# A change to a kernel

A Trainium2 kernel in Tile for eight cores. Each change is traced through the code before it is run; then its result is given, and at the end why.

## The inputs

From the reference program:

~~~python
kernel_name = 'mk_prb_d1_jaxref_r8_58dbd1'
~~~

The reference program's inputs, by name, type and shape, before any split over the cores:

~~~text
L0_attn_x: bfloat16 [16, 512, 128]
L0_attn_ln_g: bfloat16 [128]
L0_attn_ln_b: bfloat16 [128]
L0_attn_Wq: bfloat16 [128, 128]
L0_attn_bq: bfloat16 [128]
L0_attn_Wk: bfloat16 [128, 128]
L0_attn_bk: bfloat16 [128]
L0_attn_Wv: bfloat16 [128, 128]
L0_attn_bv: bfloat16 [128]
L0_ffn_router_w: bfloat16 [8, 128]
L0_ffn_expert_bias: bfloat16 [8]
L0_ffn_w1: bfloat16 [8, 256, 128]
L0_ffn_w3: bfloat16 [8, 256, 128]
L0_ffn_w2: bfloat16 [8, 128, 256]
L0_ffn_sw1: bfloat16 [2, 256, 128]
L0_ffn_sw3: bfloat16 [2, 256, 128]
L0_ffn_sw2: bfloat16 [2, 128, 256]
~~~

## The kernel

This version passes the check below. Parts that the changes do not touch are left out, as marked.

~~~python
import ml_dtypes
import numpy as np
from concourse import mybir
import concourse.bass as bass
F32 = mybir.dt.float32
BF = mybir.dt.bfloat16
I32 = mybir.dt.int32
U32 = mybir.dt.uint32
AF = mybir.ActivationFunctionType
ALU = mybir.AluOpType
AX = mybir.AxisListType
EPS = 1e-5
SHIFT = 60.0
SAFE_BOUND = 132.0
NT = 23
def input_shard_spec():
    return {"L0_attn_x": (("core_a", "core_b", "hbm"), None, None)}
def _consts():
    p = np.arange(128)
    ident = np.eye(128)
    blockones = (p[:, None] // 8 == np.arange(16)[None, :]).astype(np.float64)
    sel = np.zeros((128, 64))
# ... lines 23 to 25 left out
    before = (p[:, None] < p[None, :]).astype(np.float64)
    row = np.tile(p[None, :].astype(np.float64), (128, 1))
# ... lines 28 to 37 left out
    iota = np.tile(np.arange(8, dtype=np.float32)[None, :], (128, 1))
    e = np.arange(8)
    before8 = np.tile((e[None, :] < e[:, None]).astype(np.float32).reshape(1, 64), (128, 1))
    iota24 = np.tile(np.arange(24, dtype=np.float32)[None, :], (128, 1))
    fc = np.concatenate(
        [mk, iota, np.eye(128), spare, 1.0 - spare, before8, p[:, None], iota24], axis=1
    ).astype(np.float32)
    return bfc, fc
def kernel(tc, ins, outs):
# ... lines 47 to 52 left out
    xn_d = nc.dram_tensor("xn_dram", [1024, 128], BF)
    y_d = nc.dram_tensor("y_dram", [128 * NT, 128], F32)
    with tc.sbuf_pool(name="sb", bufs=1) as sb, tc.sbuf_pool(name="work", bufs=2) as wk, tc.sbuf_pool(
        name="pp", bufs=15
    ) as pp, tc.sbuf_pool(name="wp", bufs=4) as wpool, tc.sbuf_pool(name="gp", bufs=3) as gp, tc.psum_pool(name="psS", bufs=3) as psS, tc.psum_pool(name="psB", bufs=1) as psB:
        x_sb = sb.tile([128, 2, 4, 128], BF, name="x_sb")
        for b in range(2):
            nc.sync.dma_start(out=x_sb[:, b], in_=x[b].rearrange("(p j) d -> p j d", p=128))
        bfc = sb.tile([128, 976], BF, name="bfc")
        nc.scalar.dma_start(out=bfc[:, 0:208], in_=bfc_d[:, 0:208])
        fc = sb.tile([128, 237], F32, name="fc")
        ident, blk, sel = bfc[:, 0:128], bfc[:, 128:144], bfc[:, 144:208]
        before, row128 = bfc[:, 208:336], bfc[:, 336:464]
# ... lines 66 to 69 left out
        w1s = sb.tile([128, 4, 128], BF, name="w1s")
        w3s = sb.tile([128, 4, 128], BF, name="w3s")
        w2s = sb.tile([128, 2, 2, 128], BF, name="w2s")
        wcat = sb.tile([128, 3, 16, 128], BF, name="wcat")
        xg = sb.tile([128, 24, 128], BF, name="xg")
        w2r = xg[:, 0:16].rearrange("p (a e) d -> p a e d", a=2)
        wts = {}
        xrT = sb.tile([128, 2, 512], BF, name="xrT")
        wqkv = sb.tile([128, 3, 128], BF, name="wqkv")
        def tload(dst, src):
            nc.sync.dma_start(out=dst, in_=src, transpose=True)
# ... lines 81 to 86 left out
        def late_loads():
            tload(wcat[:, 0].rearrange("p t h -> p (t h)"), ins["L0_ffn_w1"].rearrange("e h d -> (e h) d"))
            tload(wcat[:, 1].rearrange("p t h -> p (t h)"), ins["L0_ffn_w3"].rearrange("e h d -> (e h) d"))
            tload(w2r.rearrange("p a e d -> p a (e d)"), ins["L0_ffn_w2"].rearrange("e d h -> (e d) h"))
            for a in range(2):
                nc.sync.dma_start(out=wcat[:, 2].rearrange("p (e a) d -> p a e d", a=2)[:, a], in_=w2r[:, a])
            nc.sync.dma_start(out=bfc[:, 464:976], in_=bfc_d[:, 464:976])
        def small_loads():
            tload(w3s[:].rearrange("p t h -> p (t h)"), ins["L0_ffn_sw3"].rearrange("e h d -> (e h) d"))
            tload(w2s[:].rearrange("p a e d -> p a (e d)"), ins["L0_ffn_sw2"].rearrange("e d h -> (e d) h"))
        vecs = sb.tile([128, 3], BF, name="vecs")
        for i, n in enumerate(("L0_attn_ln_g", "L0_attn_ln_b", "L0_attn_bq")):
            nc.gpsimd.dma_start(out=vecs[:, i : i + 1], in_=ins[n][:].rearrange("(p o) -> p o", o=1))
        bv = sb.tile([128, 128], BF, name="bv")
# ... lines 101 to 103 left out
        rw_n = sb.tile([8, 128], BF, name="rw_n")
        nc.gpsimd.dma_start(out=rw_n[:], in_=ins["L0_ffn_router_w"][:, :])
        eb = sb.tile([128, 8], BF, name="eb")
# ... lines 107 to 109 left out
        epsc = sb.tile([128, 1], F32, name="epsc")
        nc.vector.memset(epsc[:, 0:1], EPS)
        onesb = sb.tile([128, 128], BF, name="onesb")
        nc.vector.memset(onesb[:], 1.0)
        kg = sb.tile([128, 4, 2, 512], BF, name="kg")
        vp = sb.tile([128, 2, 4, 16, 32], BF, name="vp")
        def clear_v(b, eng):
            eng.memset(vp[:, b].rearrange("p k h c -> p (k h c)").bitcast(F32), 0.0)
            eng.memset(vp[:, b, :, :, 8:9], 1.0)
        clear_v(0, nc.vector)
        warm = sb.tile([128, 2], F32, name="warm")
        nc.scalar.activation(warm[:, 0:1], epsc[:, 0:1], AF.Sqrt)
        bc = lambda ap, sh: ap.to_broadcast(sh)
        mv = sb.tile([128, 2, 4, 2], F32, name="mv")
        rs = sb.tile([128, 2, 2, 4], F32, name="rs")
        xn = sb.tile([128, 2, 4, 128], BF, name="xn")
        xb = sb.tile([128, 2, 4, 128], BF, name="xb")
        xnT = sb.tile([128, 2, 512], BF, name="xnT")
        xaT = sb.tile([128, 2, 512], BF, name="xaT")
        sts = sb.tile([128, 2, 4, 6], F32, name="sts")
        def stat(b, j):
            nc.vector.bn_stats(sts[:, b, j], x_sb[:, b, j])
        def aggr(b, j):
            nc.vector.bn_aggr(mv[:, b, j], sts[:, b, j])
        ve = sb.tile([128, 2, 2, 4], F32, name="ve")
        mhalf = sb.tile([128, 8], F32, name="mhalf")
        nc.vector.memset(mhalf[:], -0.5)
        def var_eps(b, kind):
            if kind:
                nc.vector.tensor_scalar(ve[:, b, 1], mv[:, b, :, 1], 1.0 + EPS, EPS * EPS, ALU.mult, ALU.add)
            else:
                nc.vector.tensor_scalar(ve[:, b, 0], mv[:, b, :, 1], EPS, None, ALU.add)
        def rstd_pow(out_, in_):
            nc.gpsimd.tensor_tensor(out_, in_, mhalf[:, 0 : in_.shape[1]], ALU.pow)
        nmr = sb.tile([128, 2, 4], F32, name="nmr")
        def norm_rows(b, kind, js=range(4)):
            dst = (xn, xb)[kind]
            for j in js:
                rstd = rs[:, b, kind, j : j + 1]
                if b == 0:
                    nc.vector.tensor_scalar(
                        dst[:, b, j], x_sb[:, b, j], mv[:, b, j, 0:1], rstd, ALU.subtract, ALU.mult
                    )
                else:
                    nc.gpsimd.tensor_scalar(
                        dst[:, b, j], x_sb[:, b, j], rstd, nmr[:, kind, j : j + 1], ALU.mult, ALU.add
                    )
        tps = {}
        def norm_t(b, kind, tag):
            tp = tps[b, kind] = bank(tag, BF, "tp")
            for j in range(4):
                nc.tensor.transpose(tp[:, j * 128 : j * 128 + 128], (xn, xb)[kind][:, b, j], ident)
        def norm_evac(b, kind):
            if kind == 0:
                if b == 0:
                    nc.scalar.activation(xnT[:, b], tps[b, 0][:], AF.Copy)
                else:
                    nc.vector.tensor_copy(xnT[:, b], tps[b, 0][:])
            else:
                nc.vector.tensor_scalar(xaT[:, b], tps[b, 1][:], vecs[:, 0:1], vecs[:, 1:2], ALU.mult, ALU.add)
        def bank(tag, dtype=F32, name="bk"):
            return (psS if tag == "S" else psB).tile([128, 512], dtype, name=name, tag=tag)
        scr = sb.tile([128, 2048], BF, name="scr")
        ggs = sb.tile([128, 2, 4, 512], BF, name="ggs")
        th = scr[:].bitcast(F32).rearrange("p (a t) -> p a t", a=2)
        opened = []
        def open_gate(dst, hp, w):
            nc.scalar.activation(th[:, :, 0:w], hp[:, :, 0:w], AF.Tanh, scale=0.5)
            opened.append((dst, hp, w))
        def shut_gate():
            for dst, hp, w in opened:
                nc.vector.scalar_tensor_tensor(dst, th[:, :, 0:w], 1.0, hp[:, :, 0:w], ALU.add, ALU.mult)
            opened.clear()
        def shared_h1(b, pair):
            hp = psS.tile([128, 2, 512], F32, name="hp", tag="S")
            u = 2 * pair
            for i in range(2):
                nc.tensor.matmul(hp[:, i], lhsT=w1s[:, u + i], rhs=xnT[:, b], start=True, stop=True)
            if b == 0:
                nc.scalar.activation(ggs[:, b, u : u + 2], hp[:], AF.Silu)
            else:
                open_gate(ggs[:, b, u : u + 2], hp, 512)
        def shared_h3(b, u, tag):
            h3 = bank(tag, name="h3")
            nc.tensor.matmul(h3[:], lhsT=w3s[:, u], rhs=xnT[:, b], start=True, stop=True)
            nc.vector.tensor_tensor(ggs[:, b, u], h3[:], ggs[:, b, u], ALU.mult)
        base = sb.tile([128, 2, 4, 128], F32, name="base")
        def shared_w2(b, tag, qts=range(4)):
            fp = bank(tag, name="fp")
            for qt in qts:
                for u in range(4):
                    nc.tensor.matmul(
                        fp[:, qt * 128 : qt * 128 + 128],
                        lhsT=ggs[:, b, u, qt * 128 : qt * 128 + 128],
                        rhs=w2s[:, u % 2, u // 2],
                        start=(u == 0),
                        stop=(u == 3),
                    )
            bv_ = base[:, b].rearrange("p q d -> p (q d)")
            xv = x_sb[:, b].rearrange("p q d -> p (q d)")
            if b == 0:
                nc.vector.tensor_tensor(bv_, fp[:], xv, ALU.add)
            else:
                nc.vector.scalar_tensor_tensor(bv_, fp[:], 0.5, xv, ALU.mult, ALU.add)
        idx = sb.tile([128, 24], U32, name="idx")
        s_u = sb.tile([128, 2, 8], U32, name="s_u")
        wch = sb.tile([128, 2, 8], F32, name="wch")
        ek = sb.tile([1, 24], I32, name="ek")
        xgT, ggr = {}, {}
        gg1 = sb.tile([128, 2, 512], BF, name="gg1")
        ysb = sb.tile([128, 512], F32, name="ysb")
        yg = wcat[:, 0:2].rearrange("p m u d -> p (m u d)").bitcast(F32).rearrange("p (t c d) -> p t c d", t=8, c=2)
        def tiles(g):
            return range(4 * g, min(4 * g + 4, NT))
        def dispatch(g):
            for k in tiles(g):
                nc.gpsimd.indirect_dma_start(
                    out=xg[:, k],
                    out_offset=None,
                    in_=xn_d[:, :],
                    in_offset=bass.IndirectOffsetOnAxis(ap=idx[:, k : k + 1], axis=0),
                )
        def fetch(g):
            wts[g] = wpool.tile([128, 4, 3, 2, 128], BF, name="wt")
            for i, k in enumerate(tiles(g)):
                v = nc.values_load(
                    ek[0:1, k : k + 1],
                    engines=[mybir.EngineType.SP],
                    min_val=0,
                    max_val=14,
                    skip_runtime_bounds_check_because="clamped to 7 and doubled when computed",
                )
                nc.sync.dma_start(out=wts[g][:, i], in_=wcat[:, :, bass.ds(v, 2)])
        def turn(g):
            n = len(tiles(g))
            xgT[g] = gp.tile([128, 4, 128], BF, name="xgT")
            nc.sync.dma_start(
                out=xgT[g][:, 0:n], in_=xg[:, 4 * g : 4 * g + n].rearrange("p a d -> p (a d)"), transpose=True
            )
        def routed_h1(g):
            hp = psS.tile([128, 2, 512], F32, name="hp", tag="S")
            w = 128 * len(tiles(g))
            for h in range(2):
                for i, k in enumerate(tiles(g)):
                    nc.tensor.matmul(
                        hp[:, h, 128 * i : 128 * i + 128],
                        lhsT=wts[g][:, i, 0, h],
                        rhs=xgT[g][:, i],
                        start=True,
                        stop=True,
                    )
            ggr[g] = gg1
            open_gate(ggr[g][:, :, 0:w], hp, w)
        def routed_h3(g, h, tag):
            h3 = bank(tag, name="h3")
            w = 128 * len(tiles(g))
            for i, k in enumerate(tiles(g)):
                nc.tensor.matmul(
                    h3[:, 128 * i : 128 * i + 128], lhsT=wts[g][:, i, 1, h], rhs=xgT[g][:, i], start=True, stop=True
                )
            nc.vector.tensor_tensor(ggr[g][:, h, 0:w], h3[:, 0:w], ggr[g][:, h, 0:w], ALU.mult)
        def routed_w2(g, tag):
            yp = bank(tag, name="y")
            n = len(tiles(g))
            for i, k in enumerate(tiles(g)):
                for h in range(2):
                    nc.tensor.matmul(
                        yp[:, 128 * i : 128 * i + 128],
                        lhsT=ggr[g][:, h, 128 * i : 128 * i + 128],
                        rhs=wts[g][:, i, 2, h],
                        start=(h == 0),
                        stop=(h == 1),
                    )
            nc.vector.tensor_copy(ysb[:, 0 : 128 * n], yp[:, 0 : 128 * n])
            nc.sync.dma_start(
                out=y_d[512 * g : 512 * g + 128 * n, :].rearrange("(a p) d -> p a d", p=128),
                in_=ysb[:, 0 : 128 * n].rearrange("p (a d) -> p a d", d=128),
            )
        def collect(t):
            for c in range(2):
                nc.gpsimd.indirect_dma_start(
                    out=yg[:, t, c],
                    out_offset=None,
                    in_=y_d[:, :],
                    in_offset=bass.IndirectOffsetOnAxis(ap=s_u[:, c, t : t + 1], axis=0),
                )
        def combine(t):
            for c in range(2):
                bt = base[:, t // 4, t % 4]
                nc.vector.scalar_tensor_tensor(bt, yg[:, t, c], wch[:, c, t : t + 1], bt, ALU.mult, ALU.add)
        qT = sb.tile([128, 2, 512], BF, name="qT")
        qx = sb.tile([128, 3, 2, 512], BF, name="qx")
        kT = sb.tile([128, 2, 512], BF, name="kT")
        kc = sb.tile([128, 2, 512], BF, name="kc")
        nkb = sb.tile([128, 2], F32, name="nkb")
        def QG(g, b, cols, r):
            return qT[r, b, cols] if g == 0 else qx[r, g - 1, b, cols]
        ps = {}
        bqs = sb.tile([128, 1], F32, name="bqs")
        def q_part(b, tag):
            pq = bank(tag, name="pq")
            nc.tensor.matmul(pq[:], lhsT=wqkv[:, 0], rhs=xaT[:, b], start=True, stop=True)
            ps["q", b] = pq
        def q_evac(b):
            if b == 0:
                nc.scalar.activation(qT[:, b], ps["q", b][:], AF.Identity, bias=bqs[:], scale=8.0**-0.5)
            else:
                nc.vector.tensor_scalar(qT[:, b], ps["q", b][:], vecs[:, 2:3], 8.0**-0.5, ALU.add, ALU.mult)
        def q_copies(b):
            nc.sync.dma_start(out=qx[:, :, b], in_=qT[:, b].unsqueeze(1).to_broadcast([128, 3, 512]))
        def k_part(b, tag):
            pk = bank(tag, name="pk")
            nc.tensor.matmul(pk[:], lhsT=wqkv[:, 1], rhs=xaT[:, b], start=True, stop=True)
            ps["k", b] = pk
        def k_evac(b):
            nc.vector.tensor_scalar(
                kT[:, b], ps["k", b][:], 1.0, 0.0, ALU.mult, ALU.add, accum_out=nkb[:, b : b + 1]
            )
            nc.vector.tensor_scalar(nkb[:, b : b + 1], nkb[:, b : b + 1], -1.0 / 512, None, ALU.mult)
        def k_centre(b):
            eng = nc.vector
            eng.tensor_scalar(kc[:, b], kT[:, b], 1.0, nkb[:, b : b + 1], ALU.mult, ALU.add)
        def k_mask(b, gs):
            for g in gs:
                if b or g == 0:
                    nc.vector.tensor_scalar(
                        kg[:, g, b], kT[:, b], nkb[:, b : b + 1], kmask[:, g : g + 1], ALU.add, ALU.mult
                    )
                else:
                    nc.gpsimd.tensor_scalar(kg[:, g, b], kc[:, b], kmask[:, g : g + 1], 0.0, ALU.mult, ALU.add)
        def v_part(b, tag):
            pv = psB.tile([128, 4, 128], F32, name="pv", tag=tag)
            for kt in range(4):
                nc.tensor.matmul(
                    pv[:, kt], lhsT=xaT[:, b, kt * 128 : kt * 128 + 128], rhs=wqkv[:, 2], start=True, stop=True
                )
            ps["v", b] = pv
        def v_evac(b):
            nc.vector.tensor_tensor(
                vp[:, b, :, :, 0:8],
                ps["v", b][:].rearrange("p k (h d) -> p k h d", d=8),
                bc(bv[:].rearrange("p (h d) -> p h d", d=8).unsqueeze(1), [128, 4, 16, 8]),
                ALU.add,
            )
        rt = {}
        def router_a(tag):
            rp = bank(tag, BF, "rp")
            nc.tensor.transpose(rp[:, 0:8], rw_n[:], ident[0:8, 0:8])
            rt["rwT"] = sb.tile([128, 8], BF, name="rwT")
            nc.vector.tensor_copy(rt["rwT"][:], rp[:, 0:8])
        def router_mm(tag):
            rwT = rt["rwT"]
            lp = rt["lp"] = psB.tile([128, 9, 8], F32, name="lp", tag=tag)
            for t in range(8):
                lhs = xrT[:, t // 4].rearrange("d (p j) -> d j p", j=4)[:, t % 4]
                nc.tensor.matmul(lp[:, t], lhsT=lhs, rhs=rwT[:], start=True, stop=True)
            nc.tensor.matmul(lp[:, 8], lhsT=onesb[:], rhs=rwT[:], start=True, stop=True)
        def router_steps():
            lp = rt["lp"]
            S = [128, 8, 8]
            ls = sb.tile([128, 9, 8], F32, name="ls")
            nc.vector.tensor_copy(ls[:], lp[:])
            yield
            lg = sb.tile(S, F32, name="lg")
            t1 = sb.tile(S, F32, name="t1")
# ... lines 375 to 388 left out
            mx = sb.tile(S, F32, name="mx")
            ix = sb.tile(S, U32, name="ix")
            for t in range(8):
                nc.vector.max(mx[:, t], lg[:, t])
            yield
            df = rt["df"] = sb.tile([128, 8], F32, name="df")
# ... lines 395 to 398 left out
            oh = sb.tile([128, 2, 8, 8], F32, name="oh")
# ... lines 400 to 402 left out
            m = sb.tile([128, 64], BF, name="m")
            flat = lambda ap: ap.rearrange("p t e -> p (t e)")
            nc.vector.tensor_tensor(m[:], flat(oh[:, 0]), flat(oh[:, 1]), ALU.add)
            yield
            rk = bank(rt["tag"], name="rk")
            nc.tensor.matmul(rk[:, 64:72], lhsT=onesb[:], rhs=m[:, 0:8], start=True, stop=False, skip_group_check=True)
            for t in range(1, 8):
                nc.tensor.matmul(
                    rk[:, 64:72], lhsT=onesb[:], rhs=m[:, 8 * t : 8 * t + 8], start=False, stop=(t == 7),
                    skip_group_check=True,
                )
            nc.tensor.matmul(rk[:, 0:64], lhsT=before, rhs=m[:], start=True, stop=False, skip_group_check=True)
            for t in range(1, 8):
                nc.tensor.matmul(
                    rk[:, 8 * t : 64], lhsT=onesb[:], rhs=m[:, 0 : 64 - 8 * t], start=False, stop=(t == 7),
                    skip_group_check=True,
                )
            nq = sb.tile([128, 8], F32, name="nq")
            nc.vector.tensor_scalar(nq[:], rk[:, 64:72], 1.0 / 128, None, ALU.mult)
            yield
            c88 = sb.tile(S, F32, name="c88")
            nc.vector.tensor_tensor(c88[:], bc(iota8.unsqueeze(1), S), bc(nq[:].unsqueeze(2), S), ALU.is_lt)
            te = sb.tile([128, 8], F32, name="te")
            nc.vector.tensor_reduce(te[:], c88[:], op=ALU.add, axis=AX.X)
            yield
            b88 = before8.rearrange("p (e f) -> p e f", e=8)
            nc.vector.tensor_tensor(c88[:], b88, bc(te[:].unsqueeze(1), S), ALU.mult)
            tb = sb.tile([128, 8], F32, name="tb")
            nc.vector.tensor_reduce(tb[:], c88[:], op=ALU.add, axis=AX.X)
            yield
            sl = sb.tile(S, F32, name="sl")
# ... lines 434 to 441 left out
            sf = sb.tile([128, 16], F32, name="sf")
            nc.vector.tensor_reduce(sf[:], oh[:].rearrange("p c t e -> p (c t) e"), op=ALU.add, axis=AX.X)
            yield
            su = s_u[:].rearrange("p c t -> p (c t)")
            nc.vector.tensor_copy(su, sf[:])
            au = sb.tile([128, 16], U32, name="au")
            nc.vector.tensor_scalar(au[:], su, 7, None, ALU.logical_shift_right)
            af = sb.tile([128, 16], F32, name="af")
            nc.vector.tensor_copy(af[:], au[:])
            bf = sb.tile([128, 16], F32, name="bf")
            nc.vector.scalar_tensor_tensor(bf[:], af[:], -128.0, sf[:], ALU.mult, ALU.add)
            yield
            oa = sb.tile([128, 2, 8, 24], BF, name="oa")
            A = [128, 16, 24]
            oa3 = oa[:].rearrange("p c t a -> p (c t) a")
            nc.vector.tensor_tensor(oa3, bc(iota24.unsqueeze(1), A), bc(af[:].unsqueeze(2), A), ALU.is_equal)
            pa = sb.tile([128, 16, 2, 24], BF, name="pa")
# ... lines 459 to 465 left out
            for i in range(16):
                eng = nc.vector if i < 11 else nc.gpsimd
                eng.tensor_scalar(ob[:, i], row128, bf[:, i : i + 1], None, ALU.is_equal)
            yield
            ik = bank(rt["tag"], name="ik")
            for i in range(16):
                nc.tensor.matmul(
# ... lines 473 to 478 left out
            ee = sb.tile([1, 8], F32, name="ee")
            nc.vector.tensor_tensor(ee[:], tb[0:1], te[0:1], ALU.add)
            ce = sb.tile([1, 24, 8], F32, name="ce")
            E8 = [1, 24, 8]
            nc.vector.tensor_tensor(ce[:], bc(ee[:].unsqueeze(1), E8), bc(iota24[0:1].unsqueeze(2), E8), ALU.is_le)
            ef = sb.tile([1, 24], F32, name="ef")
            nc.vector.tensor_reduce(ef[:], ce[:], op=ALU.add, axis=AX.X)
            nc.vector.tensor_scalar(ek[:], ef[:], 7.0, 2.0, ALU.min, ALU.mult)
            ih = sb.tile([128, 24], F32, name="ih")
# ... lines 488 to 490 left out
        def router_th():
            th = rt["th"] = sb.tile([128, 8], F32, name="th")
            nc.scalar.activation(th[:], rt["df"][:], AF.Tanh, scale=0.5)
        def router_weights():
            th = rt["th"]
            nc.vector.tensor_scalar(wch[:, 0], th[:], 0.25, 0.25, ALU.mult, ALU.add)
            nc.vector.tensor_scalar(wch[:, 1], th[:], -0.25, 0.25, ALU.mult, ALU.add)
        yall = sb.tile([128, 2, 4, 4, 4, 8], F32, name="yall")
        flag = sb.tile([1, 2], I32, name="flag")
        sq = scr[:, 0:1024].rearrange("p (i t) -> p i t", i=2)
        bd = {}
        def squares(b):
            eng = nc.vector if b else nc.gpsimd
            eng.tensor_tensor(sq[:, 0], qT[:, b], qT[:, b], ALU.mult)
            nc.vector.tensor_tensor(sq[:, 1], kc[:, b], kc[:, b], ALU.mult)
        def bound_mm(tag):
            np_ = bank(tag, name="np")[:, 0:128].rearrange("p (t i h) -> p t i h", t=4, i=2)
            for t in range(4):
                for i in range(2):
                    nc.tensor.matmul(
                        np_[:, t, i], lhsT=sq[:, i, t * 128 : t * 128 + 128], rhs=blk, start=True, stop=True
                    )
            bd["np"] = np_
        def bound_a():
            bd["nm"] = wk.tile([128, 32], F32, name="nm")
            nc.vector.tensor_reduce(bd["nm"][:], bd["np"].rearrange("p t i h -> p (i h) t"), op=ALU.max, axis=AX.X)
        def bound_b(tag):
            tp = bank(tag, name="nmT")[0:32, 0:128]
            nc.tensor.transpose(tp, bd["nm"][:], identf)
            bd["cm"] = wk.tile([32, 1], F32, name="cm32")
            nc.vector.tensor_reduce(bd["cm"][:], tp, op=ALU.max, axis=AX.X)
        def bound_c(tag, b):
            rp = bank(tag, name="rowp")[0:1, 0:32]
            nc.tensor.matmul(rp, lhsT=bd["cm"][:], rhs=identf[0:32, 0:32], start=True, stop=True)
            row = wk.tile([1, 32], F32, name="row")
            nc.vector.tensor_copy(row[:], rp)
            nc.vector.tensor_tensor(row[:, 0:16], row[:, 0:16], row[:, 16:32], ALU.mult)
            bm = wk.tile([1, 1], F32, name="bm")
            nc.vector.tensor_reduce(bm[:], row[:, 0:16], op=ALU.max, axis=AX.X)
            nc.vector.tensor_scalar(flag[:, b : b + 1], bm[:], SAFE_BOUND * SAFE_BOUND, None, ALU.is_le)
        cmx = sb.tile([128, 4, 16], F32, name="cmx")
        cmb = sb.tile([128, 4, 16], BF, name="cmb")
        cmt = sb.tile([16, 4, 128], BF, name="cmt")
        def true_max(b):
            for h in range(16):
                j, g = h // 4, h % 4
                r = slice(32 * j, 32 * j + 32)
                for qp in range(2):
                    s2 = psS.tile([128, 2, 512], F32, name="s2", tag="S")
                    for i in range(2):
                        q0 = (2 * qp + i) * 128
                        nc.tensor.matmul(
                            s2[:, i], lhsT=QG(g, b, slice(q0, q0 + 128), r), rhs=kg[r, g, b], start=True, stop=True
                        )
                    nc.vector.tensor_reduce(cmx[:, 2 * qp : 2 * qp + 2, h], s2[:], op=ALU.max, axis=AX.X)
            nc.vector.tensor_scalar(cmb[:], cmx[:], -1.0, SHIFT, ALU.mult, ALU.add)
            cp = psS.tile([16, 4, 128], BF, name="cmp", tag="S")
            for qt in range(4):
                nc.tensor.transpose(cp[:, qt], cmb[:, qt], ident)
            nc.vector.tensor_copy(cmt[:], cp[:])
            for g in range(4):
                nc.vector.tensor_scalar(kg[:, g, b], kg[:, g, b], spare[:, g : g + 1], None, ALU.add)
                pl = bank("S", name="pl")
                nc.tensor.matmul(
                    pl[:], lhsT=place[0:16, g], rhs=cmt[:].rearrange("h q t -> h (q t)"), start=True, stop=True
                )
                qd = qT[:, b] if g == 0 else qx[:, g - 1, b]
                nc.vector.scalar_tensor_tensor(qd, qd, kept[:, g : g + 1], pl[:], ALU.mult, ALU.add)
        outt = sb.tile([128, 2, 4, 4, 4, 8], BF, name="outt")
        ptiles, avt = {}, {}
        groups = [(b, qh, g) for b in range(2) for qh in range(2) for g in range(4)]
        def halves(G, kp):
            i = G - 12
            return i // 2, 2 * (i % 2) + kp
        def scores_half(G, kp, split):
            qp, g = halves(G, kp)
            ss = [psS.tile([128, 2, 4, 2, 64], F32, name="s", tag="S") for _ in range(2)]
            for jps in ((1,), (0,)) if split else ((0, 1),):
                for kt in range(4):
                    for jp in jps:
                        for j in (2 * jp, 2 * jp + 1):
                            r = slice(32 * j, 32 * j + 32)
                            nc.tensor.matmul(
                                ss[j // 2][:, j % 2, kt],
                                lhsT=kg[r, g, 1, kt * 128 : kt * 128 + 128],
                                rhs=QG(g, 1, slice(256, 512), r).rearrange("r (q p) -> r q p", q=2)[
                                    :, :, 64 * qp : 64 * qp + 64
                                ],
                                start=True,
                                stop=True,
                            )
                for jp in jps:
                    p = ptiles[G, kp, jp] = pp.tile([128, 2, 4, 128], BF, name="p")
                    nc.scalar.activation(p[:], ss[jp][:].rearrange("k j t q p -> k j t (q p)"), AF.Exp, bias=-SHIFT)
        def scores(G, kp, split=False, redo=False):
            b, qh, g = groups[G]
            if G >= 12:
                scores_half(G, kp, split)
                return
            ss = [psS.tile([128, 2, 2, 256], F32, name="s", tag="S") for _ in range(2)]
            for jps in ((1,), (0,)) if split else ((0, 1),):
                for k2 in range(2):
                    kt = 2 * kp + k2
                    for jp in jps:
                        for j in (2 * jp, 2 * jp + 1):
                            r = slice(32 * j, 32 * j + 32)
                            nc.tensor.matmul(
                                ss[j // 2][:, j % 2, k2],
                                lhsT=kg[r, g, b, kt * 128 : kt * 128 + 128],
                                rhs=QG(g, b, slice(qh * 256, qh * 256 + 256), r),
                                start=True,
                                stop=True,
                            )
                for jp in jps:
                    if not redo:
                        ptiles[G, kp, jp] = pp.tile([128, 2, 2, 256], BF, name="p")
                    nc.scalar.activation(ptiles[G, kp, jp][:], ss[jp][:], AF.Exp, bias=-SHIFT)
        def weighted(G, kp, jps=(0, 1)):
            b, qh, g = groups[G]
            if kp == 0 and 0 in jps:
                avt[G] = psB.tile([128, 512], F32, name="av", tag="m0")
            av = avt[G]
            if G >= 12:
                g = halves(G, kp)[1]
                for kt in range(4):
                    for jp in jps:
                        for i in range(2):
                            j = 2 * jp + i
                            nc.tensor.matmul(
                                av[32 * j : 32 * j + 32, 128 * kp : 128 * kp + 128],
                                lhsT=vp[:, 1, kt, 4 * j + g],
                                rhs=ptiles[G, kp, jp][:, i, kt],
                                start=(kt == 0),
                                stop=(kt == 3),
                                skip_group_check=True,
                            )
                return
            for k2 in range(2):
                kt = 2 * kp + k2
                for jp in jps:
                    for i in range(2):
                        j = 2 * jp + i
                        nc.tensor.matmul(
                            av[32 * j : 32 * j + 32, 0:256],
                            lhsT=vp[:, b, kt, 4 * j + g],
                            rhs=ptiles[G, kp, jp][:, i, k2],
                            start=(kt == 0),
                            stop=(kt == 3),
                            skip_group_check=True,
                        )
        avss = {}
        def av_evac(G, cols=slice(0, 256)):
            avss[G] = wk.tile([128, 256], BF, name="avs")
            nc.vector.tensor_copy(avss[G][:, cols], avt[G][:, cols])
        def finish_half(G, tag, kps=(0, 1)):
            qp, g = halves(G, kps[0])
            n = len(kps)
            r = slice(64 * qp, 64 * qp + 64)
            ypb = psB.tile([128, 512], F32, name="yp", tag=tag)
            yp = ypb[r, 0 : 128 * n].rearrange("p (k q c) -> p k q c", k=n, q=2)
            for i, kp in enumerate(kps):
                for q in range(2):
                    c = 128 * kp + 64 * q
                    nc.tensor.matmul(yp[:, i, q], lhsT=avss[G][:, c : c + 64], rhs=sel, start=True, stop=True)
            normalize(ypb, r, g, n)
        def normalize(ypb, r, g, n, between=None):
            yp = ypb[r, 0 : 128 * n].rearrange("p (k j c) -> p k j c", k=n, c=16)
            rc = wk.tile([128, 2, 8], F32, name="rch")
            nc.vector.reciprocal(rc[r, 0:n], yp[:, :, :, 8])
            if between:
                between()
            nc.vector.tensor_tensor(
                yall[r, 1, 2:4].rearrange("p q j g d -> p g (q j) d")[:, g : g + n],
                yp[:, :, :, 0:8],
                bc(rc[r, 0:n].unsqueeze(3), [r.stop - r.start, n, 8, 8]),
                ALU.mult,
            )
        def weighted_direct(ypb, kp, jp):
            for q in range(2):
                for j in (2 * jp, 2 * jp + 1):
                    c = 64 * q + 16 * j
                    for kt in range(4):
                        nc.tensor.matmul(
                            ypb[64:128, c : c + 16],
                            lhsT=ptiles[15, kp, jp][:, j % 2, kt, 64 * q : 64 * q + 64],
                            rhs=vp[:, 1, kt, 4 * j + 2 + kp, 0:16],
                            start=(kt == 0),
                            stop=(kt == 3),
                        )
        def finish(G, tag="m1"):
            if G >= 12:
                finish_half(G, tag)
                return
            b, qh, g = groups[G]
            avs = avss.pop(G)
            ypb = psB.tile([128, 512], F32, name="yp", tag=tag)
            yp = ypb[:, 0:128].rearrange("p (q j c) -> p q j c", q=2, j=4)
            for q in range(2):
                nc.tensor.matmul(
                    yp[:, q].rearrange("p j c -> p (j c)"),
                    lhsT=avs[:, q * 128 : q * 128 + 128],
                    rhs=sel,
                    start=True,
                    stop=True,
                )
            rc = wk.tile([128, 2, 4], F32, name="rc")
            nc.vector.reciprocal(rc[:], yp[:, :, :, 8])
            qs = slice(2 * qh, 2 * qh + 2)
            nc.vector.tensor_tensor(
                yall[:, b, qs, :, g], yp[:, :, :, 0:8], bc(rc[:].unsqueeze(3), [128, 2, 4, 8]), ALU.mult
            )
        def last_add(qp, g0, g1):
            r = slice(64 * qp, 64 * qp + 64)
            merge = lambda ap: ap[r, 1, 2:4].rearrange("p q j g d -> p (q j) (g d)")[:, :, 8 * g0 : 8 * g1]
            nc.vector.tensor_tensor(
                merge(outt),
                merge(yall),
                base[r, 1, 2:4].rearrange("p q (j e) -> p (q j) e", j=4)[:, :, 8 * g0 : 8 * g1],
                ALU.add,
            )
        every = sb.tile([128, 4, 8, 256], BF, name="every")
        def send(c, r=slice(0, 128)):
            b, qh = c // 2, c % 2
            qs = slice(2 * qh, 2 * qh + 2)
            src = outt[r, b, qs].rearrange("p q j g d -> p (q j g d)")
            if c < 3:
                nc.vector.tensor_tensor(
                    src,
                    yall[:, b, qs].rearrange("p q j g d -> p (q j g d)"),
                    base[:, b, qs].rearrange("p q d -> p (q d)"),
                    ALU.add,
                )
            got = every[r, c]
            name = "s%d_%d" % (c, r.start)
            with tc.collective(replica_groups=[list(range(8))], shared_outs=[got], sems=1, stream=name) as cc:
                (recv,) = cc.sems
                inc = cc.remote_dma_broadcast_einops(got, src, remote_sem=recv, repeat="R p f -> S p R f")
                cc.wait_inc(recv, inc, acquire=[got])
            ov = out.rearrange("(r b) (p h f) d -> b h p r (f d)", b=2, p=128, h=2)[b, qh, r]
            half = ov.shape[0] // 2
            for h in (slice(0, half), slice(half, 2 * half)):
                nc.sync.dma_start(out=ov[h], in_=got[h])
        def send_last():
            rs_ = [slice(64, 88), slice(88, 128)]
            src = [outt[r, 1, 2:4].rearrange("p q j g d -> p (q j g d)") for r in rs_]
            got = [every[r, 3] for r in rs_]
# ... lines 737 to 746 left out
        E = mybir.EngineType
        A, B = "m0", "m1"
        with tc.manual_schedule(engines={E.PE, E.Activation, E.DVE, E.Pool, E.SP}):
            def keep_warm(n, pool, tag):
                wm = pool.tile([128, 512], F32, name="wm", tag=tag)
                for i in range(n):
                    nc.tensor.matmul(
                        wm[:].rearrange("p (a c) -> p a c", a=4),
                        lhsT=onesb[:],
                        rhs=onesb[:].unsqueeze(1).to_broadcast([128, 4, 128]),
                        start=True,
                        stop=True,
                    )
            keep_warm(10, psS, "S")
            clear_v(1, nc.gpsimd)
            stat(0, 0)
# ... lines 763 to 773 left out
            norm_rows(0, 1)
            norm_t(0, 1, A)
            norm_rows(0, 0)
            norm_t(0, 0, B)
            norm_evac(0, 1)
            norm_evac(0, 0)
            nc.vector.tensor_scalar(bqs[:], vecs[:, 2:3], 8.0**-0.5, None, ALU.mult)
            k_part(0, A)
            q_part(0, "S")
            q_evac(0)
            k_evac(0)
            q_copies(0)
            k_mask(0, (0,))
            small_loads()
            nc.sync.dma_start(out=xn_d[0:512, :].rearrange("(j p) d -> p j d", p=128), in_=xn[:, 0])
# ... lines 789 to 792 left out
            squares(0)
            k_mask(0, (1,))
            stat(1, 1)
            stat(1, 2)
# ... lines 797 to 803 left out
            rstd_pow(merged(rs, 1), merged(ve, 1))
            scores(0, 0)
            router_a(B)
            bound_mm(A)
            bound_a()
            router_mm(B)
            bound_b(A)
            rt["tag"] = B
            R = router_steps()
            step = lambda: next(R)
            step()
            bound_c(A, 0)
            step()
            scores(0, 1)
            nc.vector.scalar_tensor_tensor(
                nmr[:], rs[:, 1], -1.0, bc(mv[:, 1, :, 0].unsqueeze(1), [128, 2, 4]), ALU.mult, ALU.mult
            )
            step()
            step()
            norm_rows(1, 0)
            nc.sync.dma_start(out=xn_d[512:1024, :].rearrange("(j p) d -> p j d", p=128), in_=xn[:, 1])
            k_mask(0, (2, 3))
            norm_rows(1, 1)
            step()
            v_part(0, A)
            step()
            step()
            scores(1, 0)
            step()
            v_evac(0)
            step()
            step()
            scores(1, 1)
            router_th()
            def redo_if_unsafe(b, spec):
                v = nc.values_load(flag[0:1, b : b + 1], min_val=0, max_val=1)
                with tc.If(v == 0):
                    true_max(b)
                    for G in spec:
                        for kp in range(2):
                            scores(G, kp, redo=True)
            redo_if_unsafe(0, (0, 1))
            def av(G):
                weighted(G, 0)
                weighted(G, 1)
                av_evac(G)
            h1_at = {5: (0,), 6: (1,), 7: (2,), 8: (3,), 9: (4,), 10: (5,)}
            late = False
            for G in range(2, 16):
                now = h1_at.get(G - 1, ())
                before_ = h1_at.get(G - 2, ())
                scores(G, 0)
                if G == 2:
                    step()
                    step()
                    step()
                    step()
                    av(0)
                elif G == 3:
                    step()
                    finish(0)
                    dispatch(0)
                    fetch(0)
                    dispatch(1)
                    router_weights()
                else:
                    finish(G - 2)
                for gg in before_:
                    routed_w2(gg, A)
                if G == 5:
                    bound_c(A, 1)
                    k_mask(1, (2, 3))
                if G == 14:
                    shared_w2(1, A)
                if G == 12:
                    for t in range(8):
                        collect(t)
                shut_gate()
                if G == 15:
                    for t in (6, 7):
                        combine(t)
                    last_add(0, 0, 4)
                    send(3, slice(0, 64))
                av(G - 1)
                scores(G, 1, split=late)
                late = False
                for gg in now:
                    routed_h3(gg, 0, B)
                    routed_h3(gg, 1, A)
                if G == 5:
                    redo_if_unsafe(1, ())
                for gg in h1_at.get(G, ()):
                    routed_h1(gg)
                    late = True
                if G == 2:
                    step()
                if G == 3:
                    finish(1)
                    norm_t(1, 1, B)
                    norm_evac(1, 1)
                    k_part(1, A)
                    k_evac(1)
                    q_part(1, B)
                    q_evac(1)
                    q_copies(1)
                    turn(0)
                    fetch(1)
                    turn(1)
                    for gg in range(2, 6):
                        dispatch(gg)
                if G == 4:
                    k_centre(1)
                    squares(1)
                    shared_h3(0, 0, A)
                    shared_h3(0, 1, B)
                    bound_mm(A)
                    bound_a()
                    fetch(2)
                    turn(2)
                    fetch(3)
                    k_mask(1, (0, 1))
                    bound_b(B)
                if G == 5:
                    shared_h3(0, 2, A)
                    shared_h3(0, 3, B)
                if G == 6:
                    turn(3)
                    v_part(1, B)
                    v_evac(1)
                if G == 7:
                    fetch(4)
                    turn(4)
                    norm_t(1, 0, B)
                    norm_evac(1, 0)
                if G == 8:
                    fetch(5)
                    turn(5)
                    shared_w2(0, B)
                if G in (11, 12):
                    shared_h1(1, G - 11)
                    late = True
                if G in (12, 13):
                    shared_h3(1, 2 * (G - 12), B)
                    shared_h3(1, 2 * (G - 12) + 1, A)
                if G == 13:
                    combine(0)
                    combine(1)
                    send(0)
                    combine(2)
                    combine(3)
                    send(1)
                if G == 14:
                    combine(4)
                    combine(5)
                    send(2)
            last = slice(64, 128)
            yp2 = psB.tile([128, 512], F32, name="yp2", tag=B)
            weighted_direct(yp2, 0, 0)
            weighted_direct(yp2, 0, 1)
            finish_half(14, A)
            yp3 = psS.tile([128, 512], F32, name="yp3", tag="S")
            weighted_direct(yp3, 1, 0)
            weighted_direct(yp3, 1, 1)
            normalize(yp2, last, 2, 1, between=lambda: last_add(1, 0, 2))
            normalize(yp3, last, 3, 1, between=lambda: last_add(1, 2, 3))
            last_add(1, 3, 4)
            send_last()
~~~

## The check

Each version is built for the chip and then run in the instruction-level simulator with its race detector on. The run must end, and the outputs must be finite and agree with the reference within bounds. A version can fail by a data race, a semaphore race, a deadlock, NaN or inf, wrong values, a read of memory that it has not written, or a refusal by the build. The simulator fills memory that was never written with NaN and refuses most reads of bytes that still belong to an earlier tile. Tile gives a tile its slot at its first write; tiles of one tag take their slots in the order in which the code first writes them, while other ready work may be reordered; a deadlock over slots is found when the kernel is built.

## Change 1, to the kernel above

~~~diff
--- before.py
+++ after.py
@@ -535,22 +535,20 @@
             for h in range(16):
                 j, g = h // 4, h % 4
                 r = slice(32 * j, 32 * j + 32)
-                for qp in range(2):
-                    s2 = psS.tile([128, 2, 512], F32, name="s2", tag="S")
-                    for i in range(2):
-                        q0 = (2 * qp + i) * 128
-                        nc.tensor.matmul(
-                            s2[:, i], lhsT=QG(g, b, slice(q0, q0 + 128), r), rhs=kg[r, g, b], start=True, stop=True
-                        )
-                    nc.vector.tensor_reduce(cmx[:, 2 * qp : 2 * qp + 2, h], s2[:], op=ALU.max, axis=AX.X)
+                for qt in range(4):
+                    s2 = bank("m0", name="s2")
+                    nc.tensor.matmul(
+                        s2[:], lhsT=QG(g, b, slice(128 * qt, 128 * qt + 128), r), rhs=kg[r, g, b], start=True, stop=True
+                    )
+                    nc.vector.tensor_reduce(cmx[:, qt, h : h + 1], s2[:], op=ALU.max, axis=AX.X)
             nc.vector.tensor_scalar(cmb[:], cmx[:], -1.0, SHIFT, ALU.mult, ALU.add)
-            cp = psS.tile([16, 4, 128], BF, name="cmp", tag="S")
+            cp = bank("m0", BF, "cmp")[0:16, :].rearrange("h (q t) -> h q t", q=4)
             for qt in range(4):
                 nc.tensor.transpose(cp[:, qt], cmb[:, qt], ident)
-            nc.vector.tensor_copy(cmt[:], cp[:])
+            nc.vector.tensor_copy(cmt[:], cp)
             for g in range(4):
                 nc.vector.tensor_scalar(kg[:, g, b], kg[:, g, b], spare[:, g : g + 1], None, ALU.add)
-                pl = bank("S", name="pl")
+                pl = bank("m0", name="pl")
                 nc.tensor.matmul(
                     pl[:], lhsT=place[0:16, g], rhs=cmt[:].rearrange("h q t -> h (q t)"), start=True, stop=True
                 )
@@ -582,7 +580,23 @@
                 for jp in jps:
                     p = ptiles[G, kp, jp] = pp.tile([128, 2, 4, 128], BF, name="p")
                     nc.scalar.activation(p[:], ss[jp][:].rearrange("k j t q p -> k j t (q p)"), AF.Exp, bias=-SHIFT)
-        def scores(G, kp, split=False, redo=False):
+        def redo_scores(G, kp):
+            b, qh, g = groups[G]
+            for j in range(4):
+                r = slice(32 * j, 32 * j + 32)
+                s1 = bank("m0", name="s1")
+                for k2 in range(2):
+                    kt = 2 * kp + k2
+                    nc.tensor.matmul(
+                        s1[:, 256 * k2 : 256 * k2 + 256],
+                        lhsT=kg[r, g, b, kt * 128 : kt * 128 + 128],
+                        rhs=QG(g, b, slice(qh * 256, qh * 256 + 256), r),
+                        start=True,
+                        stop=True,
+                    )
+                p = ptiles[G, kp, j // 2][:, j % 2].rearrange("k t q -> k (t q)")
+                nc.scalar.activation(p, s1[:], AF.Exp, bias=-SHIFT)
+        def scores(G, kp, split=False):
             b, qh, g = groups[G]
             if G >= 12:
                 scores_half(G, kp, split)
@@ -602,8 +616,7 @@
                                 stop=True,
                             )
                 for jp in jps:
-                    if not redo:
-                        ptiles[G, kp, jp] = pp.tile([128, 2, 2, 256], BF, name="p")
+                    ptiles[G, kp, jp] = pp.tile([128, 2, 2, 256], BF, name="p")
                     nc.scalar.activation(ptiles[G, kp, jp][:], ss[jp][:], AF.Exp, bias=-SHIFT)
         def weighted(G, kp, jps=(0, 1)):
             b, qh, g = groups[G]
@@ -841,121 +854,122 @@
                     true_max(b)
                     for G in spec:
                         for kp in range(2):
-                            scores(G, kp, redo=True)
+                            redo_scores(G, kp)
             redo_if_unsafe(0, (0, 1))
             def av(G):
                 weighted(G, 0)
                 weighted(G, 1)
                 av_evac(G)
-            h1_at = {5: (0,), 6: (1,), 7: (2,), 8: (3,), 9: (4,), 10: (5,)}
+            h1_at = {5: 0, 6: 1, 7: 2, 8: 3, 9: 4, 10: 5}
+            h3_at = {G + 1: g for G, g in h1_at.items()}
+            w2_at = {G + 2: g for G, g in h1_at.items()}
             late = False
             for G in range(2, 16):
-                now = h1_at.get(G - 1, ())
-                before_ = h1_at.get(G - 2, ())
                 scores(G, 0)
                 if G == 2:
                     step()
                     step()
                     step()
+                    av(0)
                     step()
-                    av(0)
-                elif G == 3:
                     step()
-                    finish(0)
-                    dispatch(0)
-                    fetch(0)
-                    dispatch(1)
+                else:
+                    if G == 3:
+                        step()
+                        finish(1, A)
+                        dispatch(0)
+                        fetch(0)
+                        dispatch(1)
+                    av(G - 1)
+                if G == 3:
+                    norm_t(1, 1, B)
+                    norm_evac(1, 1)
                     router_weights()
-                else:
-                    finish(G - 2)
-                for gg in before_:
-                    routed_w2(gg, A)
+                if G == 4:
+                    q_part(1, B)
+                    q_evac(1)
+                    q_copies(1)
+                    for gg in range(2, 6):
+                        dispatch(gg)
+                    turn(0)
+                    fetch(1)
+                    turn(1)
+                    fetch(2)
+                    turn(2)
                 if G == 5:
-                    bound_c(A, 1)
-                    k_mask(1, (2, 3))
+                    bound_b(B)
+                    fetch(3)
+                if G == 6:
+                    norm_t(1, 0, B)
+                    norm_evac(1, 0)
+                if G == 7:
+                    turn(3)
+                if G in w2_at:
+                    routed_w2(w2_at[G], B)
                 if G == 14:
-                    shared_w2(1, A)
+                    shared_w2(0, B)
+                if G == 15:
+                    shared_w2(1, B)
+                shut_gate()
                 if G == 12:
                     for t in range(8):
                         collect(t)
-                shut_gate()
-                if G == 15:
-                    for t in (6, 7):
-                        combine(t)
-                    last_add(0, 0, 4)
-                    send(3, slice(0, 64))
-                av(G - 1)
                 scores(G, 1, split=late)
                 late = False
-                for gg in now:
-                    routed_h3(gg, 0, B)
-                    routed_h3(gg, 1, A)
-                if G == 5:
-                    redo_if_unsafe(1, ())
-                for gg in h1_at.get(G, ()):
-                    routed_h1(gg)
-                    late = True
                 if G == 2:
-                    step()
+                    av(1)
+                    finish(0, A)
+                elif G < 15:
+                    finish(G - 1, A)
                 if G == 3:
-                    finish(1)
-                    norm_t(1, 1, B)
-                    norm_evac(1, 1)
-                    k_part(1, A)
+                    k_part(1, B)
                     k_evac(1)
-                    q_part(1, B)
-                    q_evac(1)
-                    q_copies(1)
-                    turn(0)
-                    fetch(1)
-                    turn(1)
-                    for gg in range(2, 6):
-                        dispatch(gg)
                 if G == 4:
                     k_centre(1)
                     squares(1)
-                    shared_h3(0, 0, A)
-                    shared_h3(0, 1, B)
-                    bound_mm(A)
+                    bound_mm(B)
                     bound_a()
-                    fetch(2)
-                    turn(2)
-                    fetch(3)
+                if G == 5:
                     k_mask(1, (0, 1))
-                    bound_b(B)
-                if G == 5:
-                    shared_h3(0, 2, A)
-                    shared_h3(0, 3, B)
+                    bound_c(B, 1)
                 if G == 6:
-                    turn(3)
-                    v_part(1, B)
+                    v_part(1, A)
                     v_evac(1)
+                    k_mask(1, (2, 3))
                 if G == 7:
                     fetch(4)
                     turn(4)
-                    norm_t(1, 0, B)
-                    norm_evac(1, 0)
+                    redo_if_unsafe(1, ())
                 if G == 8:
                     fetch(5)
                     turn(5)
-                    shared_w2(0, B)
+                if G in h3_at:
+                    routed_h3(h3_at[G], 0, B)
+                    routed_h3(h3_at[G], 1, B)
+                if G in h1_at:
+                    routed_h1(h1_at[G])
+                    late = True
                 if G in (11, 12):
                     shared_h1(1, G - 11)
                     late = True
-                if G in (12, 13):
-                    shared_h3(1, 2 * (G - 12), B)
-                    shared_h3(1, 2 * (G - 12) + 1, A)
-                if G == 13:
+                for b, u in {3: (), 4: (), 12: ((0, 0), (0, 1), (1, 0)), 13: ((0, 2), (0, 3), (1, 1)),
+                             14: ((1, 2), (1, 3))}.get(G, ()):
+                    shared_h3(b, u, B)
+                if G == 14:
                     combine(0)
                     combine(1)
                     send(0)
                     combine(2)
                     combine(3)
                     send(1)
-                if G == 14:
+                if G == 15:
                     combine(4)
                     combine(5)
                     send(2)
+                    combine(6)
+                    combine(7)
+                    last_add(0, 0, 4)
+                    send(3, slice(0, 64))
             last = slice(64, 128)
             yp2 = psB.tile([128, 512], F32, name="yp2", tag=B)
             weighted_direct(yp2, 0, 0)
~~~

### Trace

1. The diff, in order.
 - `true_max`: s2, cmp and pl move from psS tag "S" (two-bank slots) to psB "m0" (one bank), one query tile per trip.
 - New `redo_scores`: s1 in "m0", rewriting existing ptiles. `scores` loses `redo`.
 - `h1_at` now holds integers; `h3_at` and `w2_at` are added.
 - Loop: from G=3 on `av(G - 1)` stays before `scores(G, 1)`, and up to G=14 `finish(G - 1, A)` follows it, in "m0"; at G=2 `av(1)` now comes after `scores(2, 1)`. The work of batch 1, the fetches, turns, w2 and shared FFN move. At each G, `routed_h3` now comes after the `if G == 7` and `if G == 8` blocks. `redo_if_unsafe(1, ())` moves from G=5 to G=7.

2. PSUM space. psS has 3 slots of 2 banks, so 6; psB has m0 and m1, one bank each. The total is 8, unchanged. s2 and s1 are [128,512] F32, 2048 bytes, one bank. The cmp tile is BF [128,512], viewed as `[0:16, :]` and split into 4×128, which matches `cmt` [16,4,128].

3. `true_max`: lhsT has 32 partitions by 128 columns, rhs is 512 wide, and the output is 128×512. The reduction writes `cmx[:, qt, h : h + 1]`, [128,1]. Trip h=0, qt=0 writes m0 and is reduced; qt=1 needs that release; the last is h=15, qt=3. Each reader directly follows its matmul, so different row tiles never write the bank together. These are legal PE and DVE accesses.

4. `redo_scores(0, 0)`: j=0 writes columns 0:256 and 256:512 of s1, and ACT writes `ptiles[0,0,0][:, 0]`, 512 values. j=3 writes `ptiles[0,0,1][:, 1]`. The layout k, j, k2, q agrees with `scores`. At this point `v_evac(0)` has already emptied m0. Nothing there is held open.

5. Router generator: the old loop called `step()` 4+1 times at G=2 and once at G=3. The new one calls it 3, then 2, then 1. Both make 6, so there is no StopIteration. router_steps is partly left out, but the order of its steps is kept. The first new m1 user, `norm_t(1, 1, B)`, comes after the sixth step.

6. av and finish: G=2 makes avs 0, then avs 1, then `finish(0, A)`. G=3 runs `finish(1, A)`, then `av(2)`, `finish(2, A)`. The avs pool has bufs=2, and each third allocation follows a finish. G=15 runs `av(14)`; `finish_half(14, A)` stays after the loop. p tiles: 8 plus 2 at `scores(2, 0)`, then `av(0)` frees 4; 15 slots are enough.

7. Batch 1: `norm_evac(1, 1)` and `k_evac(1)` at G=3, q at G=4, `k_centre`, `squares` and `bound_a` at G=4, `bound_b` and `bound_c(B, 1)` at G=5, masks at G=5 and 6, flag read at G=7. The first batch-1 scores are at G=8. Is scr overwritten while sq is needed? `bound_mm(B)` reads sq at G=4 and the first `open_gate` is at G=5, so no.

8. Shared and routed FFN: `ggr[g] = gg1` for each g. At G=7 `routed_w2(0)` reads gg1 before `shut_gate` writes g=1. At G=12 `routed_w2(5)` precedes `shut_gate` and `collect`. shared_h3 of batch 0 ends at G=13 and `shared_w2(0, B)` runs at G=14 before `combine(0)`. Batch 1 finishes h3 at G=14; `shared_w2(1, B)` is at G=15, before `combine(4)`. `last_add(0, 0, 4)` needs G=12 and 13, and `finish(13, A)` ran at G=14. The loop `for b, u in` rebinds b in `kernel`, but the helpers take b as a parameter. These orders hold.

9. Weight slots: wpool has 4. `fetch(4)` at G=7 reuses slot 0, last read by `routed_w2(0)` earlier in G=7. `fetch(5)` at G=8 follows `routed_w2(1)`. Both releases come first in the code.

10. xgT slots: gp has 3. `turn(0..2)` fill slots 0, 1 and 2. `turn(3)` at G=7 takes slot 0; the last reader of xgT[0], `routed_h3(0, 1, B)`, was at G=6. `turn(4)` at G=7 takes the slot of xgT[1]. Who reads xgT[1] last? `h3_at[7] = 1`, so `routed_h3(1, 0, B)` and `routed_h3(1, 1, B)` at G=7. They stand after the block
 `fetch(4)` / `turn(4)` / `redo_if_unsafe(1, ())`.
 Formerly `for gg in now: routed_h3(...)` preceded that `turn(4)`.

11. Does anything tie PE to SP there? `turn(4)` is an SP DMA and cannot take its slot until the h3(1) matmuls release it. Next in code is `nc.values_load(flag[...])`, with no `engines=` list, unlike fetch's `engines=[...SP]`, and then `with tc.If(v == 0)`. An If is scheduled as one discrete unit that instructions outside cannot be interleaved with, and `manual_schedule` names PE, ACT, DVE, Pool and SP, holding each to the written order. PE's h3(1) is therefore behind the If. If the unit includes SP, it is behind `turn(4)`, and `turn(4)` is behind h3(1). The cycle is turn(4) → release of xgT[1] → h3(1) → If → turn(4).

12. Could a free slot break it? Slot 0 is taken by xgT[3], first read by `routed_h1(3)` at G=8; slot 2 holds xgT[2], whose h3 is at G=8. No slot is free. Without the If, PE would simply run on to h3(1) and release the slot. That is the case at G=8: `turn(5)` waits for `routed_h3(2)`, with no If between, and PE does not depend on SP before it. So only G=7 closes a cycle.

13. Other places: the hp tile is held from the end of G to `shut_gate` in G+1; `scores(G+1, 0)` takes the other two S slots, and `shut_gate` precedes `scores(G+1, 1)`. No second cycle appears there. In the tail, yp2 takes m1 after `shared_w2(1, B)` has been read.

14. Weighing: PSUM, indices and data order hold. The one fault is at G=7, where the slot for xgT[4] depends on matmuls written after a conditional that follows `turn(4)`. It does not depend on the flag's value, since the unit must be placed either way. The remaining doubt is whether SP takes part in the If; the flag load without an engine list suggests that it does. The forecast is a slot deadlock found when the kernel is built.

Verdict before the run: it deadlocks (chance of passing: 27 in 100).

### Result

The version deadlocked.

~~~text
concourse.bass_interp.DeadlockException: Deadlock detected!
Tile xgT_1413 (needed by I-1414, InstDmaTransposeAnt from kernel.py::246) is waiting for a slot of tag 'xgT' (without tag= or offset=, a tile's tag is its name) of pool 'gp' (bufs=3); all of that tag's slots are held by xgT_1090, xgT_1109, xgT_1362.
If the tiles on a line above must be live at the same time, raise bufs= for their tag or give some of them another tag.
Core 0, ins I-1420, InstTensorLoad from kernel.py::852 deadlocked waiting for instruction I-1414, InstDmaTransposeAnt from kernel.py::246 to start in instruction I-1420
Core 0, ins I-1423, InstRegisterAlu from kernel.py::852 deadlocked waiting for instruction I-1420, InstTensorLoad from kernel.py::852 to start in instruction I-1423
Core 0, ins I-1425, InstRegisterAlu from kernel.py::852 deadlocked waiting for instruction I-1423, InstRegisterAlu from kernel.py::852 to start in instruction I-1425
Core 0, ins I-1429, BassTileConditionalBlock from kernel.py::853 deadlocked waiting for instruction I-1428, InstSeqAssert from kernel.py::852 to start in instruction I-1429
Core 0, ins I-1429, BassTileConditionalBlock from kernels/tile_own_98780dee8
~~~

## Trying a fix

Step 11 found it: I-1414 is `turn(4)`, I-1420 the flag load, I-1429 the If. Held xgT_1090, xgT_1109 and xgT_1362 are groups 1, 2 and 3. The last line is cut. Putting the If before `turn(4)` frees PE to reach `routed_h3(1, ...)` and release xgT_1090.

~~~diff
--- before.py
+++ after.py
@@ -938,7 +938,7 @@
                     k_mask(1, (2, 3))
                 if G == 7:
+                    redo_if_unsafe(1, ())
                     fetch(4)
                     turn(4)
-                    redo_if_unsafe(1, ())
                 if G == 8:
                     fetch(5)
~~~

The If then needs nothing written after it: `turn(3)` waits only for h3(0) at G=6, m0 is free after `finish(6, A)`, and the batch-1 masks and flag are ready. `turn(4)` waits on SP while PE runs h3(1). `turn(5)` has no If behind it. No tile or bank is added. The weight slot of `fetch(4)` is free since `routed_w2(0)`. The remaining risk is a fault in the rearranged later groups that the build never reached. Chance of passing: 86 in 100.

The patched version passed the check.

The run confirms that the build places every slot and that the later groups pass; the patched version was not run on a chip. The patch removes the cycle itself. "`turn(3)` waits only for h3(0)" holds for its slot; it also reads what `dispatch(3)` writes. `fetch(4)` and `turn(4)` lose their place ahead of the conditional. Writing `routed_h3` ahead of `turn(4)` is another place to mend.

## Why change 1 failed

The cause follows from the message's slot report and the code's order. Under `tc.manual_schedule` the listed engines keep the written order, and a Tile `If` is one unit. A slot wait written before it, on an engine that it or its flag load uses, therefore cannot rest on a reader written after it on an engine that it holds. The printed lines end at the `If`; that the matmuls of `routed_h3(1, ...)` stand behind it is read from the code's order, and the pass of the patched version agrees. The unchanged kernel was protected by having `routed_h3` before `turn(4)` at G=7, and its second conditional at G=5.

On a chip. The build stops while the instructions are being ordered, so no program exists and nothing reaches a chip.

The trace in hindsight. The forecast was right, by the right cause. Steps 10 and 11 decided it and hold.

The result settles the doubt of step 14 whether the flag load without an `engines=` list is tied to SP's order: `I-1420` waits for `I-1414`. The pass bears out step 12 on G=8: the patched version keeps `turn(5)` ahead of `routed_h3(2, ...)`, with no conditional between, and it builds. Step 5 rested partly on left-out lines of router_steps, though the count of calls is printed.

To carry over. When a conditional with its load of a runtime value is moved in a manually ordered Tile kernel, or slot users are moved across one, list the pool tiles whose first write stands before it on an engine that it uses. Check that the last readers of the slots they reuse are also written before it, where those readers run on an engine that it holds.
